# Layer 1: group-norm statistics of the next batch moved ahead and spectrum evacuation moved to ScalarE in `forward`; the `mix` pipeline deepened by one frequency with split weight loads

A Trainium2 kernel in raw Bass, reviewed for correctness before it was run.

## The reference

~~~python
import numpy as np
import jax
import jax.numpy as jnp
def _softmax(x, axis=-1):
    return jax.nn.softmax(x, axis=axis)
def _gelu(x):
    return jax.nn.gelu(x, approximate=True)
def _silu(x):
    return jax.nn.silu(x)
def _sigmoid(x):
    return jax.nn.sigmoid(x)
def _layernorm(x, axis=-1, eps=1e-5):
    m = jnp.mean(x, axis=axis, keepdims=True)
    v = jnp.var(x, axis=axis, keepdims=True)
    return (x - m) / jnp.sqrt(v + eps)
def _scatter_add(tgt, idx, src, axis=0):
    return tgt.at[idx].add(src)
def _segment_sum(src, seg, n):
    return jax.ops.segment_sum(src, seg, n)
kernel_name = 'mk_conv_preact_d2_conv_nchw512_d85425'
def setup_inputs(seed: int = 0):
    np.random.seed(seed)
    _w = jnp.asarray
    def _rec_inputs():
        import jax
        import jax.numpy as jnp
        _gk = jax.random.key(seed)
        x = -0.000125 + 0.9999 * jax.random.normal(jax.random.fold_in(_gk, 1), (16, 512, 64, 64), jnp.float32)
        return x
    x = _rec_inputs()
    def _L0_conv_setup():
        import jax, jax.numpy as jnp
        import numpy as np
        B, C, H, W, K = (16, 512, 64, 64, 7)
        LN_EPS = 1e-05
        key = jax.random.key(seed)
        ks = jax.random.split(key, 6)
        x = jax.random.normal(ks[0], (B, C, H, W), dtype=jnp.float32)
        K_w = jax.random.normal(ks[1], (K * K, C), dtype=jnp.float32) * 0.02
        K_b = jnp.zeros((K * K,), dtype=jnp.float32)
        conv0_w = jax.random.normal(ks[2], (C, C), dtype=jnp.float32) * 0.02
        conv0_b = jnp.zeros((C,), dtype=jnp.float32)
        ln_w = jnp.ones((C, K, K), dtype=jnp.float32)
        ln_b = jnp.zeros((C, K, K), dtype=jnp.float32)
        conv1_w = jax.random.normal(ks[3], (C, C), dtype=jnp.float32) * 0.02
        conv1_b = jnp.zeros((C,), dtype=jnp.float32)
        return {'x': x, 'K_w': K_w, 'K_b': K_b, 'conv0_w': conv0_w, 'conv0_b': conv0_b, 'ln_w': ln_w, 'ln_b': ln_b, 'conv1_w': conv1_w, 'conv1_b': conv1_b}
    _L0_conv_all = _L0_conv_setup()
    _L0_conv_in = {k: v for k, v in _L0_conv_all.items() if k in ('K_w', 'K_b', 'conv0_w', 'conv0_b', 'ln_w', 'ln_b', 'conv1_w', 'conv1_b', )}
    del _L0_conv_all
    def _L1_conv_setup():
        import jax, jax.numpy as jnp
        import numpy as np
        IN_CH = OUT_CH = M1 = M2 = 64
        B, S1, S2 = (16, 512, 64)
        key = jax.random.key(seed)
        kx, k1, k2 = jax.random.split(key, 3)
        scale = 1.0 / (IN_CH * OUT_CH)
        x = jax.random.normal(kx, (B, S1, S2, M2), dtype=jnp.float32)
        weights1 = scale * jax.random.normal(k1, (IN_CH, OUT_CH, M1, M2), dtype=jnp.float32)
        weights2 = scale * jax.random.normal(k2, (IN_CH, OUT_CH, M1, M2), dtype=jnp.float32)
        return {'x': x, 'weights1': weights1, 'weights2': weights2}
    _L1_conv_all = _L1_conv_setup()
    _L1_conv_in = {k: v for k, v in _L1_conv_all.items() if k in ('weights1', 'weights2', )}
    del _L1_conv_all
    return {
        "x": x,
        "L0_conv_K_w": _L0_conv_in["K_w"],
        "L0_conv_K_b": _L0_conv_in["K_b"],
        "L0_conv_conv0_w": _L0_conv_in["conv0_w"],
        "L0_conv_conv0_b": _L0_conv_in["conv0_b"],
        "L0_conv_ln_w": _L0_conv_in["ln_w"],
        "L0_conv_ln_b": _L0_conv_in["ln_b"],
        "L0_conv_conv1_w": _L0_conv_in["conv1_w"],
        "L0_conv_conv1_b": _L0_conv_in["conv1_b"],
        "L1_conv_weights1": _L1_conv_in["weights1"],
        "L1_conv_weights2": _L1_conv_in["weights2"],
    }
def reference(x, L0_conv_K_w, L0_conv_K_b, L0_conv_conv0_w, L0_conv_conv0_b, L0_conv_ln_w, L0_conv_ln_b, L0_conv_conv1_w, L0_conv_conv1_b, L1_conv_weights1, L1_conv_weights2):
    import jax
    import jax.numpy as jnp
    def _L0_conv_ref(x, K_w, K_b, conv0_w, conv0_b, ln_w, ln_b, conv1_w, conv1_b):
        import jax, jax.numpy as jnp
        import numpy as np
        B, C, H, W, K = (16, 512, 64, 64, 7)
        LN_EPS = 1e-05
        b, c, h, w = x.shape
        kk = K_w.shape[0]
        k = int(round(kk ** 0.5))
        hw = h * w
        query = x.reshape(b, c, hw)
        key = jnp.einsum('bchw,oc->bohw', x, K_w) + K_b[None, :, None, None]
        key = key.reshape(b, kk, hw).transpose(0, 2, 1)
        key = jax.nn.softmax(key, axis=1)
        filters = jnp.einsum('bcn,bnk->bck', query, key).reshape(b, c, k, k)
        filters = jnp.einsum('bcij,oc->boij', filters, conv0_w) + conv0_b[None, :, None, None]
        mean = jnp.mean(filters, axis=(1, 2, 3), keepdims=True)
        var = jnp.var(filters, axis=(1, 2, 3), keepdims=True)
        filters = (filters - mean) * jax.lax.rsqrt(var + LN_EPS)
        filters = filters * ln_w[None] + ln_b[None]
        filters = jax.nn.relu(filters)
        filters = jnp.einsum('bcij,oc->boij', filters, conv1_w) + conv1_b[None, :, None, None]
        wgt = filters.reshape(b * c, 1, k, k)
        x_r = x.reshape(1, b * c, h, w)
        pad = k // 2
        out = jax.lax.conv_general_dilated(x_r, wgt, window_strides=(1, 1), padding=[(pad, pad), (pad, pad)], feature_group_count=b * c, dimension_numbers=('NCHW', 'OIHW', 'NCHW'))
        return out.reshape(b, c, h, w)
    def _L1_conv_ref(x, weights1, weights2):
        import jax, jax.numpy as jnp
        import numpy as np
        IN_CH = OUT_CH = M1 = M2 = 64
        B, S1, S2 = (16, 512, 64)
        in_ch, out_ch, m1, m2 = weights1.shape
        b, s1 = (x.shape[0], x.shape[1])
        x_ft = jnp.fft.fft2(x.astype(jnp.complex64))
        w1 = weights1.astype(jnp.complex64)
        w2 = weights2.astype(jnp.complex64)
        out1 = jnp.einsum('bixy,ioxy->boxy', x_ft[:, :m1, :m2, :], w1)
        out2 = jnp.einsum('bixy,ioxy->boxy', x_ft[:, -m1:, :m2, :], w2)
        pad = jnp.zeros((b, s1 - 2 * m1, m2, out_ch), dtype=jnp.complex64)
        out_ft = jnp.concatenate([out1, pad, out2], axis=1)
        return jnp.real(jnp.fft.ifft2(out_ft)).astype(jnp.float32)
    def _gn(v, G=32, eps=1e-5):
        B_, C_, H_, W_ = v.shape
        g = v.reshape(B_, G, C_ // G, H_, W_)
        m = jnp.mean(g, axis=(2, 3, 4), keepdims=True)
        s = jnp.var(g, axis=(2, 3, 4), keepdims=True)
        return ((g - m) / jnp.sqrt(s + eps)).reshape(v.shape)
    def _ln_c(v, eps=1e-6):
        m = jnp.mean(v, axis=1, keepdims=True)
        s = jnp.var(v, axis=1, keepdims=True)
        return (v - m) / jnp.sqrt(s + eps)
    def _ln_t(v, eps=1e-5):
        m = jnp.mean(v, axis=-1, keepdims=True)
        s = jnp.var(v, axis=-1, keepdims=True)
        return (v - m) / jnp.sqrt(s + eps)
    def _to_tokens(v):
        B_, C_, H_, W_ = v.shape
        return v.reshape(B_, C_, H_ * W_).transpose(0, 2, 1)
    def _from_tokens(t, like):
        B_, C_, H_, W_ = like.shape
        return t.transpose(0, 2, 1).reshape(B_, C_, H_, W_)
    x = x + _L0_conv_ref(_gn(x), L0_conv_K_w, L0_conv_K_b, L0_conv_conv0_w, L0_conv_conv0_b, L0_conv_ln_w, L0_conv_ln_b, L0_conv_conv1_w, L0_conv_conv1_b)
    x = x + _L1_conv_ref(_gn(x), L1_conv_weights1, L1_conv_weights2)
    return x
_drawn_inputs = setup_inputs
def setup_inputs(seed=0):
    import zlib
    import numpy as np
    out = dict(_drawn_inputs(seed))
    spreads = {'L0_conv_K_b': (0.0, 2.0),
     'L0_conv_conv0_b': (0.0, 0.1),
     'L0_conv_ln_w': (1.0, 0.2),
     'L0_conv_ln_b': (0.0, 0.1),
     'L0_conv_conv1_b': (0.0, 0.1)}
    factors = {'L1_conv_weights1': 200.0, 'L1_conv_weights2': 200.0}
    for name, (base, spread) in spreads.items():
        noise = np.random.default_rng([zlib.crc32(name.encode()), seed]).standard_normal(out[name].shape)
        drawn = base * np.exp(spread * noise) if base else spread * noise
        out[name] = jnp.asarray(drawn.astype(out[name].dtype))
    for name, factor in factors.items():
        out[name] = (out[name] * factor).astype(out[name].dtype)
    return out
~~~

## The kernel before

This version passed the check below.

Parts that the change does not touch are left out, as marked.

~~~python
import numpy as np
from contextlib import ExitStack
import concourse.bass as bass
from concourse import mybir
from concourse.alu_op_type import AluOpType as ALU
F32 = mybir.dt.float32
ACT = mybir.ActivationFunctionType
AX = mybir.AxisListType
P = 128
B, C, H, W = 16, 512, 64, 64
HW = H * W
K = 7
TAPS = K * K
PAD = K // 2
T = C // P
GN_EPS = 1e-5
LN_EPS = 1e-5
GN_CH = 16
EROWS = 8
KBLK = H // EROWS + 1
WP = W + 2 * PAD
ERUN = KBLK * WP
XCH = EROWS * ERUN
COPIES = 4
LOADED = 2
QCH = P // (COPIES * EROWS)
QUADS = P // (QCH * EROWS)
SLOTS = QCH * QUADS
G = C // SLOTS
JQ = 2
BAND = 3 * EROWS - 1
BROW = COPIES * BAND * JQ
WIN = 2 * EROWS * JQ
XR = 4
WR = 4
GH = G // 2
TK = 64
HALF = HW // 2
NB = 512
PE_AT = {0: ["mean"], 1: ["var"], 3: ["logit_bias", "logits0"], 4: ["logits1", "logits2"],
# ... lines 41 to 44 left out
DVE_AT = {0: ["group_mean"], 1: ["group_var"], 2: ["group_rstd"], 3: ["logit_bias", "logits0"],
# ... lines 46 to 50 left out
STATS_AT = 24
XP_AT = {1 + 2 * u: u for u in range(2 * T)}
EXP_AT = 7
ROOT_AT, LN_ROOT_AT = 1, 21
BORDER_AT = {4 + 2 * u: u for u in range(2 * T)}
IMAGE_AT = 18
BAND_AT = 25
BANDS_IN = 27
AHEAD = 2
EXPAND_AHEAD = 3
ETURN_AT = [9, 11, 13, 15]
def layer0(nc, x_in, y_out, xpad, band, kw_t, k_b, c0_t, c0_b, c1_t, c1_b, ln_w, ln_b, consts, batches):
    with ExitStack() as ctx:
        def sb(name, shape):
            return ctx.enter_context(nc.sbuf_tensor(name, shape, F32))
        def sem(name):
            return ctx.enter_context(nc.semaphore(name))
# ... lines 68 to 117 left out
        def bank(name):
            return ctx.enter_context(nc.psum_tensor(name, [P, NB], F32))
# ... lines 120 to 171 left out
        NCONST = 16 * 17
        RIMS = 7
        block = ctx.enter_context(nc.Block())
        def over_batches(eng, body, peeled=1):
            body(None)
            if batches > peeled:
# ... lines 178 to 247 left out
        def _(pool):
# ... lines 249 to 295 left out
            def body(b):
                conv, a = plan(b)
                for g in range(G):
                    if conv and g + EXPAND_AHEAD < G:
                        expand(b, g + EXPAND_AHEAD)
                    elif a is not None and g + EXPAND_AHEAD >= G:
                        expand(a, g + EXPAND_AHEAD - G)
                    if a is not None:
                        prep_at(a, g)
            pool.sem_inc(expanded, 2)
            nc.gpsimd.memset(xp[:], 0.0).then_inc(pads_set, 1)
            pool.wait_ge(pads_set, 1)
            for u in range(2 * T):
                load_image(0, u)
            over_batches(pool, body, peeled=2)
        @block.scalar
        def _(act):
# ... lines 313 to 316 left out
            def pad_copy(b, u):
                t, half = divmod(u, 2)
                act.wait_ge(x_in_s[t], b * 32 + 32)
                if u >= 2 or not (isinstance(b, int) and b == 0):
                    act.wait_ge(xp_stored[half], b * (16 * T) + 16 * t)
                src = xt[:, t, :].rearrange("p (k h w) -> p h k w", h=EROWS, w=W)
                for lo, hi, k in ((0, 4, 0),) if half == 0 else ((4, EROWS - PAD, 0), (EROWS - PAD, EROWS, 1)):
                    rows = src[:, 0:EROWS - PAD] if k == 0 else src[:, EROWS - PAD:EROWS]
                    rows = rows[:, ::-1][:, lo - (EROWS - PAD) * k:hi - (EROWS - PAD) * k]
                    ins = nc.scalar.copy(xp[:, lo:hi, k:k + KBLK - 1, PAD:PAD + W], rows)
                ins.then_inc(x_padded, 1)
            def evacuate(b, g):
                s = (g // 2) % 2
                act.wait_ge(step_done, b * G + g + 1 + XR)
                if g == 0:
                    act.wait_ge(pe_step["cbias"], b + 1)
                    act.wait_ge(evacuated, b * G + 2)
                    nc.scalar.copy(cbias[:], bias_ps[:, 0:G]).then_inc(cbias_set, 1)
                    act.wait_ge(cbias_set, b + 1)
                if g % 2 == 0:
# ... lines 337 to 339 left out
            def prep_at(b, g):
# ... lines 341 to 348 left out
                if g in ETURN_AT:
                    r = ETURN_AT.index(g)
                    act.wait_ge(pe_step["eturn"], 4 * b + r + 1)
                    if r >= 2:
                        act.wait_ge(pe_step["taps"], b * 16 + 4 * (r - 1))
                    nc.scalar.copy(e_t[:, r % 2, :], eturn_ps[:]).then_inc(act_eturn, 1)
                if g == LN_ROOT_AT:
                    act.wait_ge(s_lnvar, b + 1)
                    nc.scalar.activation(ln_s[:, 3:4], ln_s[:, 2:3], ACT.Sqrt).then_inc(act_root, 1)
            def body(b):
                conv, a = plan(b)
                for g in range(G):
                    if conv:
                        evacuate(b, g)
                    if a is not None:
                        prep_at(a, g)
            over_batches(act, body)
            for s in range(2):
                act.wait_ge(stored[s], batches * 16 * EROWS * G // 4 + 16)
        @block.vector
        def _(dve):
# ... lines 370 to 389 left out
            def stats_end(b):
                settle()
                dve.sem_inc(passed, 1)
                for t in range(T):
                    done(v.bn_aggr(mv[:, t, :], stats[:, t].rearrange("p i s -> p (i s)")))
# ... lines 395 to 441 left out
            def total(b):
                dve.wait_ge(pe_step["total"], b + 1)
                v.reciprocal(rsum[:], tot_ps).then_inc(s_rsum, 1)
            def turned(b, k):
                for i in (2 * k, 2 * k + 1):
                    dve.wait_ge(pe_step["xturn"], 32 * b + i + 1)
# ... lines 448 to 461 left out
            def conv0(b):
# ... lines 463 to 466 left out
                settle()
                dve.sem_inc(passed, 1)
                v.bn_aggr(fmv[:], fstat[:]).then_inc(s_fmv, 1)
            def ln_mean(b):
# ... lines 471 to 529 left out
            for i in range(16):
                pieces[f"turned{i}"] = lambda b, i=i: turned(b, i)
            chunks = T * HW // NB
            per_step = chunks // (G - STATS_AT)
            def body(b):
                conv, a = plan(b)
                if a is None:
                    more = False
                else:
                    more = not (isinstance(a, int) and a == batches - 1)
                    n[0], base[0] = 0, a * DVE_STEPS + chunks + T
                for g in range(G):
                    if conv and g + AHEAD < G:
                        shift(b, g + AHEAD)
                    elif a is not None and g + AHEAD >= G:
                        shift(a, g + AHEAD - G)
                    if a is not None:
                        for name in DVE_AT.get(g, ()):
                            pieces[name](a)
                    if more and g >= STATS_AT:
                        for i in range(per_step):
                            stats_of(a + 1, per_step * (g - STATS_AT) + i)
                        if g == G - 1:
                            stats_end(a + 1)
                if more:
                    assert n[0] == DVE_STEPS, n
            for i in range(chunks):
                stats_of(0, i)
            stats_end(0)
            over_batches(dve, body, peeled=2)
        @block.tensor
        def _(pe):
# ... lines 562 to 564 left out
            def conv_step(b, g, s):
# ... lines 566 to 570 left out
                for jq in range(JQ):
                    for q in range(QUADS):
                        lhs = ws[:, g % WR, q, s].rearrange("p c (e q) -> p (c e) q", q=JQ)[:, :, jq]
                        rhs = xs[:, g % XR, q, :].rearrange("p (k w) -> p k w", w=WP)[
                            :, s:s + KBLK - 1, COPIES * jq:COPIES * jq + W]
                        ins = mm(out[32 * q:32 * q + 32, :], lhs, rhs, start=s == 0 and jq == 0, stop=s == 1 and jq == JQ - 1)
                if s == 1:
                    ins.then_inc(step_done, 1)
            def mean_(b):
                pe.wait_ge(s_stat, b + 1)
                mm(mean_ps, group_avg[:], mv[:, :, 0], start=True, stop=True).then_inc(pe_step["mean"], 1)
            def var_(b):
                pe.wait_ge(s_dev, b + 1)
                mm(var_ps, group_avg[:], dev[:], start=True, stop=True).then_inc(pe_step["var"], 1)
# ... lines 585 to 606 left out
            def gather(b, i):
                if i < 16 and i % 4 == 0:
                    if i:
                        pe.wait_ge(act_eturn, 4 * b + i // 4)
# ... lines 611 to 652 left out
            def bias_fold(b):
                pe.wait_ge(s_fmask, b + 1)
                if not (isinstance(b, int) and b == 0):
                    pe.wait_ge(cbias_set, b)
                for t in range(T):
                    ins = mm(bias_ps[:, 0:G], slot_sel[:, t, :], fmask[:, t, :], start=t == 0, stop=t == T - 1)
                ins.then_inc(pe_step["cbias"], 1)
            steps = {"mean": mean_, "var": var_, "logit_bias": logit_bias, "peer_max": peer_max, "total": total,
                     "taps": taps, "ln_mean": ln_mean, "ln_var": ln_var, "bias_fold": bias_fold,
                     "conv0": lambda b: dense(b, c0, fil, fil2_ps, s_fil, pe_step["conv0"]),
# ... lines 663 to 667 left out
            def body(b):
                conv, a = plan(b)
                for g in range(G):
                    work = PE_AT.get(g, ()) if a is not None else ()
                    if conv:
                        conv_step(b, g, 0)
# ... lines 674 to 680 left out
DVE_STEPS = 84
# ... lines 682 to 709 left out
FCH = 64
HALFK = H // 2 + 1
SGRP = FCH // GN_CH
RI = 2
SPEC = W * RI
KQ = 16
def forward(nc, y_out, spec, consts, batches):
    with ExitStack() as ctx:
        def sb(name, shape):
            return ctx.enter_context(nc.sbuf_tensor(name, shape, F32))
        def sem(name):
            return ctx.enter_context(nc.semaphore(name))
        img = sb("img", [P, 2, FCH, W])
        zh = sb("zh", [P, 2, 2, FCH, HALFK])
        xh = sb("xh", [P, 2, HALFK, SPEC])
        half_avg = sb("half_avg", [P, P])
        fh = sb("fh", [P, RI, 2 * HALFK])
        fw = sb("fw", [P, SPEC])
        st = sb("st", [P, SGRP, 2, 6])
        mv = sb("mv1", [P, SGRP, 2])
# ... lines 730 to 735 left out
        h_ps = [ctx.enter_context(nc.psum_tensor(f"h_ps{i}", [P, NB], F32)) for i in range(2)]
        w_ps = [ctx.enter_context(nc.psum_tensor(f"w_ps{i}", [P, NB], F32)) for i in range(2)]
        s_ps = ctx.enter_context(nc.psum_tensor("s_ps", [P, NB], F32))
        consts_in = sem("f_consts_in")
        img_in = [sem("img_in0"), sem("img_in1")]
        img_used = sem("img_used")
        s_stat, s_dev, s_var, s_root, s_norm = (sem("f_" + n) for n in ("stat", "dev", "var", "root", "norm"))
        pe_mean, pe_var = sem("f_pe_mean"), sem("f_pe_var")
        h_done = sem("h_done")
        zh_done = sem("zh_done")
        w_done = sem("w_done")
        xh_done = sem("xh_done")
        spec_out = sem("spec_out")
        spec_free = sem("spec_free")
        dve_step = sem("f_dve_step")
        passed = sem("f_passed")
        NH = FCH // 4
        NW = HALFK // 3
        STEPS = 20
        block = ctx.enter_context(nc.Block())
        def pairs(eng, body):
            with eng.Fori(0, batches // 2) as i:
                for k in range(2):
                    body(2 * i + k, k, 2 * i)
        @block.sync
        def _(sp):
            for dst, src in ((half_avg, consts["half_avg"]), (fh, consts["fh"]), (fw, consts["fw"])):
                sp.dma_start(dst[:], src).then_inc(consts_in, 16)
            def body(b, k, b0):
                sp.wait_ge(img_used, b + 1)
                for blk in range(2):
                    lo = blk * (C - FCH)
                    sp.dma_start(img[FCH * blk:FCH * (blk + 1), k], y_out[b, lo:lo + FCH].rearrange("c h w -> h c w")
                                 ).then_inc(img_in[k], 16)
            pairs(sp, body)
        @block.gpsimd
        def _(pool):
            def body(b, k, b0):
                pool.wait_ge(xh_done, b * NW + NW + 2)
                pool.dma_start(spec[:, :, b, :].rearrange("k c s -> c k s"), xh[:, k]).then_inc(spec_out, 16)
                pool.wait_ge(spec_out, b * 16 + 16)
                pool.sem_inc(spec_free, 1)
            pairs(pool, body)
        @block.vector
        def _(dve):
            v = nc.vector
            counts = []
            def body(b, k, b0):
# ... lines 784 to 787 left out
                def settle():
                    dve.wait_ge(dve_step, b * STEPS + n[0])
                dve.wait_ge(img_in[k], b0 * 16 + 32)
                flat = img[:, k].rearrange("p c w -> p (c w)")
                size = GN_CH * W
# ... lines 793 to 795 left out
                settle()
                dve.sem_inc(passed, 1)
                for g in range(SGRP):
                    done(v.bn_aggr(mv[:, g, :], st[:, g].rearrange("p i s -> p (i s)")))
# ... lines 800 to 811 left out
                dve.wait_ge(s_root, b + 1)
                dve.wait_ge(s_norm, b * SGRP + 1)
                done(v.reciprocal(rstd[:], root[:]))
                settle()
                done(v.tensor_tensor(newt[:], rstd[:], rstd[:], ALU.mult))
                dve.wait_ge(s_var, b + 1)
                settle()
                done(v.tensor_tensor(newt[:], newt[:], var[:], ALU.mult))
                settle()
                done(v.tensor_scalar(newt[:], newt[:], -0.5, 1.5, ALU.mult, ALU.add))
                settle()
                v.tensor_tensor(rstd[:], rstd[:], newt[:], ALU.mult).then_inc(dve_step, 1)
                n[0] += 1
                settle()
                for g in range(SGRP):
                    part = flat[:, size * g:size * (g + 1)]
                    v.tensor_scalar(part, part, mean[:, g:g + 1], rstd[:, g:g + 1], ALU.subtract, ALU.mult).then_inc(s_norm, 1)
                counts.append(n[0])
                for i in range(NW):
                    dve.wait_ge(w_done, b * NW + i + 2)
                    if i == 0:
                        dve.wait_ge(spec_free, b + 1)
                    v.tensor_copy(xh[:, k, 3 * i:3 * i + 3, :].rearrange("p k s -> p (k s)"), w_ps[(k * NW + i) % 2][:, 0:3 * SPEC]
                                  ).then_inc(xh_done, 1)
            dve.sem_inc(xh_done, 2)
            dve.sem_inc(s_norm, 1)
            dve.sem_inc(spec_free, 2)
            pairs(dve, body)
            assert counts[0] == STEPS, counts
        @block.scalar
        def _(act):
            act.sem_inc(zh_done, 2)
            def body(b, k, b0):
                act.wait_ge(s_var, b + 1)
                nc.scalar.activation(root[:], var[:], ACT.Sqrt).then_inc(s_root, 1)
                for i in range(NH):
                    act.wait_ge(h_done, b * NH + i + 1)
                    if i == 0:
                        act.wait_ge(w_done, b0 * NW + 1)
                    src = h_ps[i % 2][:, 0:4 * 2 * HALFK].rearrange("p (c g k) -> p c g k", c=4, g=2)
                    nc.scalar.copy(zh[:, k, :, 4 * i:4 * i + 4, :].rearrange("p g c k -> p c g k"), src).then_inc(zh_done, 1)
            pairs(act, body)
        @block.tensor
        def _(pe):
            mm = nc.tensor.matmul
            pe.wait_ge(consts_in, 48)
            pe.sem_inc(img_used, 2)
            def body(b, k, b0):
                pe.wait_ge(s_stat, b + 1)
                mm(s_ps[:, 0:SGRP], half_avg[:], mv[:, :, 0], start=True, stop=True).then_inc(pe_mean, 1)
                pe.wait_ge(s_dev, b + 1)
                mm(s_ps[:, SGRP:2 * SGRP], half_avg[:], dev[:], start=True, stop=True).then_inc(pe_var, 1)
                pe.wait_ge(s_norm, b * SGRP + SGRP + 1)
                for i in range(NH):
                    pe.wait_ge(zh_done, b * NH + i + 1)
                    for c in range(4):
                        for r in range(RI):
                            ins = mm(h_ps[i % 2][FCH * r:FCH * r + FCH, 2 * HALFK * c:2 * HALFK * (c + 1)],
                                     img[:, k, 4 * i + c, :], fh[:, r, :], start=True, stop=True)
                    ins.then_inc(h_done, 1)
                pe.wait_ge(h_done, b * NH + NH)
                pe.sem_inc(img_used, 1)
                pe.wait_ge(zh_done, b * NH + NH + 2)
                for i in range(NW):
                    pe.wait_ge(xh_done, b * NW + i + 1)
                    for j in range(3):
                        lhs = zh[:, k].rearrange("p g c k -> p (g c) k")[:, :, 3 * i + j]
                        ins = mm(w_ps[(k * NW + i) % 2][:, SPEC * j:SPEC * (j + 1)], lhs, fw[:], start=True, stop=True)
                    ins.then_inc(w_done, 1)
            pe.sem_inc(w_done, 1)
            pairs(pe, body)
def mix(nc, w1, w2, spec, mixed, cols, consts, batches):
    with ExitStack() as ctx:
        def sb(name, shape):
            return ctx.enter_context(nc.sbuf_tensor(name, shape, F32))
        def sem(name):
            return ctx.enter_context(nc.semaphore(name))
        rows_a = sb("rows_a", [P, 2, FCH, 2 * W])
        rows_b = sb("rows_b", [P, 2, FCH, 2 * W])
        even = sb("even", [P, 2, KQ, 2 * FCH])
        xk = sb("xk", [P, 2, batches, W, RI])
        xr = sb("xr", [P, 2, W, RI, batches])
        yk = sb("yk", [P, W // 4, P])
        yt = sb("yt", [P, batches * P])
        zt = sb("zt", [P, batches * P])
        gw = sb("gw", [P, P])
        m_ps = [ctx.enter_context(nc.psum_tensor(f"m_ps{i}", [P, NB], F32)) for i in range(2)]
        c_ps = [ctx.enter_context(nc.psum_tensor(f"c_ps{i}", [P, NB], F32)) for i in range(2)]
        consts_in = sem("m_consts_in")
        cleared = sem("m_cleared")
        w_in = [sem("w_in0"), sem("w_in1")]
        w0_in = sem("w0_in")
        xk_in = [sem("xk_in0"), sem("xk_in1")]
        turned = sem("m_turned")
        even_parts = sem("even_parts")
        even_done = sem("even_done")
        mixed_done = sem("mixed_done")
        y_copied = sem("y_copied")
        y_out = sem("y_out")
        yt_in = sem("yt_in")
        passed = sem("m_passed")
        c_done = sem("c_done")
        c_copied = sem("c_copied")
        z_out = sem("z_out")
        NC = batches * P // NB
        RB = RI * batches
        block = ctx.enter_context(nc.Block())
        def frequencies(eng, body):
            body(0, 0, 1, True)
            with eng.Fori(0, HALFK // 4) as i:
                for j in range(4):
                    body(4 * i + 1 + j, (1 + j) % 2, j // 2, j % 2 == 0)
        @block.sync
        def _(sp):
            sp.dma_start(gw[:], consts["gw"]).then_inc(consts_in, 16)
            for blk, w in ((0, w1), (1, w2)):
                sp.dma_start(rows_a[FCH * blk:FCH * (blk + 1), 1, :, 0:W], w[:, :, 0, :]).then_inc(w0_in, 16)
            def load_rows(kx, ring):
                for blk, w in ((0, w1), (1, w2)):
                    part = slice(FCH * blk, FCH * (blk + 1))
                    sp.dma_start(rows_a[part, ring].rearrange("p o (r w) -> p o r w", r=2), w[:, :, bass.ds(kx, 2), :]
                                 ).then_inc(w_in[ring], 16)
                    sp.dma_start(rows_b[part, ring].rearrange("p o (r w) -> p o r w", r=2), w[:, :, bass.ds(H - 1 - kx, 2), :]
                                 ).then_inc(w_in[ring], 16)
            def load_spec(kx, par):
                sp.dma_start(xk[:, par], spec[kx].rearrange("c b (k r) -> c b k r", r=RI)).then_inc(xk_in[par], 16)
            def load_mixed(kx):
                sp.dma_start(yt[:], mixed[kx].rearrange("s b c -> s (b c)")).then_inc(yt_in, 16)
            load_spec(0, 0)
            load_rows(1, 0)
            load_spec(1, 1)
            with sp.Fori(0, HALFK // 4 - 1) as i:
                for j in range(4):
                    kx = 4 * i + 1 + j
                    if j % 2 == 0:
                        sp.wait_ge(even_done, 4 * kx)
                        load_rows(kx + 2, 1 - j // 2)
                    sp.wait_ge(turned, kx)
                    load_spec(kx + 1, j % 2)
                    sp.wait_ge(y_out, kx * 128)
                    sp.sem_inc(passed, 1)
                    sp.wait_ge(c_done, kx * NC)
                    load_mixed(kx - 1)
            for kx in range(HALFK - 4, HALFK + 1):
                if kx == HALFK - 4:
                    sp.wait_ge(even_done, 4 * kx)
                    load_rows(kx + 2, 1)
                if kx + 1 < HALFK:
                    sp.wait_ge(turned, kx)
                    load_spec(kx + 1, (kx + 1) % 2)
                sp.wait_ge(y_out, kx * 128)
                sp.sem_inc(passed, 1)
                sp.wait_ge(c_done, kx * NC)
                load_mixed(kx - 1)
        @block.vector
        def _(dve):
            v = nc.vector
            v.memset(even[:], 0.0).then_inc(cleared, 1)
            dve.wait_ge(cleared, 1)
            def body(kx, par, ring, first):
                a_row, b_row = (0, 1) if first else (1, 0)
                a, bb = rows_a[:, ring], rows_b[:, ring]
                if isinstance(kx, int):
                    dve.wait_ge(w0_in, 32)
                    bb, b_row = a, 0
                elif first:
                    dve.wait_ge(w_in[ring], 16 * (kx - 1 - 2 * ring) + 64)
                a = a[:, :, W * a_row:W * (a_row + 1)]
                bb = bb[:, :, W * b_row:W * (b_row + 1)]
                for i in range(W // KQ):
                    dve.wait_ge(mixed_done, 4 * kx + i + 3)
                    for blk in range(2):
                        part = slice(FCH * blk, FCH * (blk + 1))
                        out = even[part, i % 2, :, FCH * blk:FCH * (blk + 1)].rearrange("p k o -> p o k")
                        top = W - KQ * i
                        if i == 0:
                            v.tensor_tensor(out[:, :, 0:1], a[part, :, 0:1], bb[part, :, 0:1], ALU.add).then_inc(even_parts, 1)
                            v.tensor_tensor(out[:, :, 1:KQ], a[part, :, 1:KQ], bb[part, :, W - KQ + 1:W][:, :, ::-1], ALU.add
                                            ).then_inc(even_parts, 1)
                        else:
                            v.tensor_tensor(out, a[part, :, KQ * i:KQ * (i + 1)], bb[part, :, top - KQ + 1:top + 1][:, :, ::-1],
                                            ALU.add).then_inc(even_parts, 1)
                    dve.wait_ge(even_parts, 10 * kx + 2 * i + 4)
                    dve.sem_inc(even_done, 1)
            frequencies(dve, body)
        @block.scalar
        def _(act):
            act.sem_inc(y_copied, 2)
            act.sem_inc(c_copied, 2)
            def turn(kx, par):
                act.wait_ge(xk_in[par], (kx - par) * 8 + 16)
                act.wait_ge(mixed_done, 4 * kx)
                nc.scalar.copy(xr[:, par], xk[:, par].rearrange("p b k r -> p k r b")).then_inc(turned, 1)
            def mix_out(kx):
                for i in range(4):
                    act.wait_ge(mixed_done, 4 * kx + i + 1 + 4)
                    if i == 0:
                        act.wait_ge(y_out, kx * 128)
                    nc.scalar.copy(yk[:, 4 * i:4 * i + 4].rearrange("p s c -> p (s c)"), m_ps[i % 2][:]
                                   ).then_inc(y_copied, 1)
                act.wait_ge(y_copied, 4 * kx + 4 + 2)
                dst = mixed[kx].rearrange("(s q r) b c -> q r b s c", q=4, r=RI)
                for q in range(4):
                    for r in range(RI):
                        p0 = q * 32 + r * batches
                        act.dma_start(dst[q, r], yk[p0:p0 + batches]).then_inc(y_out, 16)
            def inverse_out(kx):
                for i in range(NC):
                    act.wait_ge(c_done, kx * NC + i + 1 + NC)
                    if i == 0:
                        act.wait_ge(z_out, kx * 32)
                    nc.scalar.copy(zt[:, NB * i:NB * (i + 1)], c_ps[i % 2][:]).then_inc(c_copied, 1)
                act.wait_ge(c_copied, kx * NC + NC + 2)
                dst = cols.rearrange("w r b c -> w r (b c)")
                act.dma_start(dst[:, kx, :], zt[0:W]).then_inc(z_out, 16)
                im = H + (kx > 0) if isinstance(kx, int) and kx in (0, HALFK - 1) else H // 2 + kx
                act.dma_start(dst[:, im, :], zt[W:2 * W]).then_inc(z_out, 16)
            turn(0, 0)
            mix_out(0)
            turn(1, 1)
            mix_out(1)
            inverse_out(0)
            with act.Fori(1, HALFK // 2 - 1) as i:
                for j in range(2):
                    turn(2 * i + j, j)
                    mix_out(2 * i + j)
                    inverse_out(2 * i + j - 1)
            for kx in range(HALFK - 3, HALFK):
                turn(kx, kx % 2)
                mix_out(kx)
                inverse_out(kx - 1)
            inverse_out(HALFK - 1)
            act.wait_ge(z_out, HALFK * 32)
        @block.tensor
        def _(pe):
            mm = nc.tensor.matmul
            pe.wait_ge(consts_in, 16)
            pe.wait_ge(cleared, 1)
            pe.sem_inc(mixed_done, 4)
            pe.sem_inc(c_done, NC)
            def products(kx, par):
                pe.wait_ge(turned, kx + 1)
                for i in range(4):
                    pe.wait_ge(even_done, 4 * kx + i + 1)
                    pe.wait_ge(y_copied, 4 * kx + i + 1)
                    for s in range(4):
                        for q in range(4):
                            kw = 16 * i + 4 * s + q
                            lhs = xr[:, par, kw].rearrange("p r b -> p (r b)")
                            ins = mm(m_ps[i % 2][32 * q:32 * q + RB, P * s:P * (s + 1)], lhs, even[:, i % 2, kw % KQ, :],
                                     start=True, stop=True)
                    ins.then_inc(mixed_done, 1)
            def inverse(kx):
                pe.wait_ge(yt_in, 16 * kx + 16)
                for i in range(NC):
                    pe.wait_ge(c_copied, kx * NC + i + 1)
                    mm(c_ps[i % 2][:], gw[:], yt[:, NB * i:NB * (i + 1)], start=True, stop=True).then_inc(c_done, 1)
            products(0, 0)
            with pe.Fori(0, HALFK // 2) as i:
                for j in range(2):
                    products(2 * i + 1 + j, 1 - j)
                    inverse(2 * i + j)
            inverse(HALFK - 1)
def backward(nc, y_out, cols, consts, batches):
    with ExitStack() as ctx:
        def sb(name, shape):
            return ctx.enter_context(nc.sbuf_tensor(name, shape, F32))
        def sem(name):
            return ctx.enter_context(nc.semaphore(name))
        zb = sb("zb", [P, 2, W // 2, P])
        xb = sb("xb", [P, 2, HW])
        gh = sb("gh", [P, P])
        ps = [ctx.enter_context(nc.psum_tensor(f"d_ps{i}", [P, NB], F32)) for i in range(4)]
        consts_in = sem("b_consts_in")
        zb_in = [sem("zb_in0"), sem("zb_in1")]
        xb_in = [sem("xb_in0"), sem("xb_in1")]
        d_done = sem("d_done")
        added = sem("added")
        outs = [sem("outs0"), sem("outs1")]
        ND = W // 2 // 4
        block = ctx.enter_context(nc.Block())
        def pairs(eng, body):
            with eng.Fori(0, batches // 2) as i:
                for k in range(2):
                    body(2 * i + k, k, 2 * i)
        @block.sync
        def _(sp):
            sp.dma_start(gh[:], consts["gh"]).then_inc(consts_in, 16)
            for k in range(2):
                sp.sem_inc(outs[k], 16)
            def body(b, k, b0):
                src = cols[:, 0:H, b, :].rearrange("(u v) r c -> v r u c", v=2)
                for v in range(2):
                    if v == 0:
                        sp.wait_ge(added, b * ND - ND + 4 + 2 * ND)
                    sp.dma_start(zb[H * v:H * (v + 1), k], src[v]).then_inc(zb_in[k], 16)
                sp.wait_ge(outs[k], b0 * 16 + 16)
                for blk in range(2):
                    lo = blk * (C - FCH)
                    sp.dma_start(xb[FCH * blk:FCH * (blk + 1), k], y_out[b, lo:lo + FCH].rearrange("c h w -> c (h w)")
                                 ).then_inc(xb_in[k], 16)
            pairs(sp, body)
        @block.tensor
        def _(pe):
            pe.wait_ge(consts_in, 16)
            def body(b, k, b0):
                pe.wait_ge(zb_in[k], b0 * 16 + 32)
                for i in range(ND):
                    pe.wait_ge(added, b * ND + i + 1 + 2 * ND)
                    for j in range(4):
                        ins = nc.tensor.matmul(ps[i % 4][:, P * j:P * (j + 1)], zb[:, k, 4 * i + j, :], gh[:], start=True, stop=True)
                    ins.then_inc(d_done, 1)
            pairs(pe, body)
        @block.vector
        def _(dve):
            dve.sem_inc(added, 4 + 2 * ND)
            def body(b, k, b0):
                dve.wait_ge(xb_in[k], b0 * 16 + 32)
                img = xb[:, k].rearrange("p (h w) -> p w h", w=W)
                for i in range(ND):
                    dve.wait_ge(d_done, b * ND + i + 1)
                    cols_ = img[:, 8 * i:8 * i + 8, :]
                    nc.vector.tensor_tensor(cols_, ps[i % 4][:].rearrange("p (w h) -> p w h", w=8), cols_, ALU.add).then_inc(added, 1)
            pairs(dve, body)
        @block.scalar
        def _(act):
            def body(b, k, b0):
                act.wait_ge(added, b * ND + ND + 4 + 2 * ND)
                for blk in range(2):
                    lo = blk * (C - FCH)
                    act.dma_start(y_out[b, lo:lo + FCH].rearrange("c h w -> c (h w)"), xb[FCH * blk:FCH * (blk + 1), k]
                                  ).then_inc(outs[k], 16)
            pairs(act, body)
            for k in range(2):
                act.wait_ge(outs[k], 16 * batches + 16)
def layer1_constants():
    f = np.float32
    n = np.arange(H)
    turn = (n[:, None] * n[None]) % H
    cos, sin = np.cos(2 * np.pi * turn / H), np.sin(2 * np.pi * turn / H)
    cos[turn == H // 4] = cos[turn == 3 * H // 4] = 0
    sin[turn == H // 2] = 0
    fh = np.zeros((2, H, RI, 2, HALFK))
    for g in range(2):
        fh[g, :, 0, g], fh[g, :, 1, g] = cos[:, :HALFK], -sin[:, :HALFK]
    fw = np.zeros((RI, W, W, RI))
    fw[0, :, :, 0], fw[1, :, :, 0], fw[0, :, :, 1], fw[1, :, :, 1] = cos, sin, -sin, cos
    gw = np.zeros((W, RI, RI, W))
    gw[:, 0, 0], gw[:, 1, 0], gw[:, 0, 1], gw[:, 1, 1] = cos, -sin, sin, cos
    rows = np.zeros((H, H))
    rows[:HALFK] = 2 * cos[:HALFK]
    rows[0] /= 2
    rows[HALFK - 1] /= 2
    rows[HALFK:] = -2 * sin[1:HALFK - 1]
    rows /= 2 * HW
    gh = np.zeros((2, H, 2, H))
    gh[0, :, 0], gh[1, :, 1] = rows, rows
    half = np.zeros((P, P))
    half[:FCH, :FCH] = half[FCH:, FCH:] = 1 / FCH
    return {"half_avg": half.astype(f), "fh": fh.reshape(P, RI, 2 * HALFK).astype(f), "fw": fw.reshape(P, SPEC).astype(f),
            "gw": gw.reshape(P, P).astype(f), "gh": gh.reshape(P, P).astype(f)}
def build(nc, ap, out, consts):
    def scratch(name, shape):
        return nc.dram_tensor(name, shape, F32).ap()
    layer0(nc, ap["x"], out, scratch("xpad", [B, G * SLOTS * XCH]), scratch("band", [B, G * SLOTS * BROW]),
           ap["kw_t"], ap["k_b"], ap["c0_t"], ap["c0_b"], ap["c1_t"], ap["c1_b"], ap["ln_w"], ap["ln_b"], consts, B)
    spec = scratch("spec", [HALFK, P, B, SPEC])
    mixed = scratch("mixed", [HALFK, SPEC, B, P])
    cols = scratch("cols", [W, H + 2, B, P])
    forward(nc, out, spec, consts, B)
    mix(nc, ap["w1"], ap["w2"], spec, mixed, cols, consts, B)
    backward(nc, out, cols, consts, B)
_OUT = ((B, C, H, W), "float32")
def kernel(x, L0_conv_K_w, L0_conv_K_b, L0_conv_conv0_w, L0_conv_conv0_b, L0_conv_ln_w, L0_conv_ln_b,
           L0_conv_conv1_w, L0_conv_conv1_b, L1_conv_weights1, L1_conv_weights2):
    import concourse.bacc as bacc
    from concourse.bass_utils import run_bass_kernel_spmd
    arrays = {"x": x, "w1": L1_conv_weights1, "w2": L1_conv_weights2}
    arrays.update(layer0_layouts(*(np.asarray(a) for a in (
        L0_conv_K_w, L0_conv_K_b, L0_conv_conv0_w, L0_conv_conv0_b, L0_conv_ln_w, L0_conv_ln_b,
# ... lines 1192 to 1196 left out
    ap = {n[3:]: nc.dram_tensor(n, a.shape, F32, kind="ExternalInput").ap() for n, a in arrays.items()}
    out = nc.dram_tensor("out", _OUT[0], F32, kind="ExternalOutput").ap()
# ... lines 1199 to 1202 left out
~~~

## The change

In `forward`, TensorE computes the next batch's mean and variance inside the current batch's H-transform, and ScalarE takes the next root there. ScalarE also takes over the copies of `w_ps` into `xh`, so VectorE can run ahead to the next image. In `mix`, turning, mixing and the inverse transform are spread one frequency further apart, with the inverse two frequencies behind the products. The spectrum is loaded two frequencies ahead, and each pair of weight rows is loaded one half per frequency, to even out DMA traffic.

~~~diff
--- before.py
+++ after.py
@@ -751,13 +751,16 @@
         passed = sem("f_passed")
         NH = FCH // 4
         NW = HALFK // 3
         STEPS = 20
+        MEAN_CHUNK, VAR_CHUNK, ROOT_CHUNK = 9, 12, 14
         block = ctx.enter_context(nc.Block())
-        def pairs(eng, body):
-            with eng.Fori(0, batches // 2) as i:
+        def pairs(eng, body, ahead=0):
+            with eng.Fori(0, batches // 2 - ahead) as i:
                 for k in range(2):
                     body(2 * i + k, k, 2 * i)
+            for b in range(batches - 2 * ahead, batches):
+                body(b, b % 2, b - b % 2)
         @block.sync
         def _(sp):
             for dst, src in ((half_avg, consts["half_avg"]), (fh, consts["fh"]), (fw, consts["fw"])):
                 sp.dma_start(dst[:], src).then_inc(consts_in, 16)
@@ -826,50 +829,61 @@
                 for g in range(SGRP):
                     part = flat[:, size * g:size * (g + 1)]
                     v.tensor_scalar(part, part, mean[:, g:g + 1], rstd[:, g:g + 1], ALU.subtract, ALU.mult).then_inc(s_norm, 1)
                 counts.append(n[0])
-                for i in range(NW):
-                    dve.wait_ge(w_done, b * NW + i + 2)
-                    if i == 0:
-                        dve.wait_ge(spec_free, b + 1)
-                    v.tensor_copy(xh[:, k, 3 * i:3 * i + 3, :].rearrange("p k s -> p (k s)"), w_ps[(k * NW + i) % 2][:, 0:3 * SPEC]
-                                  ).then_inc(xh_done, 1)
-            dve.sem_inc(xh_done, 2)
             dve.sem_inc(s_norm, 1)
-            dve.sem_inc(spec_free, 2)
             pairs(dve, body)
             assert counts[0] == STEPS, counts
         @block.scalar
         def _(act):
             act.sem_inc(zh_done, 2)
-            def body(b, k, b0):
+            act.sem_inc(xh_done, 2)
+            act.sem_inc(spec_free, 2)
+            def take_root(b):
                 act.wait_ge(s_var, b + 1)
                 nc.scalar.activation(root[:], var[:], ACT.Sqrt).then_inc(s_root, 1)
+            def body(b, k, b0):
                 for i in range(NH):
                     act.wait_ge(h_done, b * NH + i + 1)
                     if i == 0:
                         act.wait_ge(w_done, b0 * NW + 1)
                     src = h_ps[i % 2][:, 0:4 * 2 * HALFK].rearrange("p (c g k) -> p c g k", c=4, g=2)
                     nc.scalar.copy(zh[:, k, :, 4 * i:4 * i + 4, :].rearrange("p g c k -> p c g k"), src).then_inc(zh_done, 1)
-            pairs(act, body)
+                    if i == ROOT_CHUNK and not (isinstance(b, int) and b == batches - 1):
+                        take_root(b + 1)
+                for i in range(NW):
+                    act.wait_ge(w_done, b * NW + i + 2)
+                    if i == 0:
+                        act.wait_ge(spec_free, b + 1)
+                    nc.scalar.copy(xh[:, k, 3 * i:3 * i + 3, :].rearrange("p k s -> p (k s)"), w_ps[(k * NW + i) % 2][:, 0:3 * SPEC]
+                                   ).then_inc(xh_done, 1)
+            take_root(0)
+            pairs(act, body, 1)
         @block.tensor
         def _(pe):
             mm = nc.tensor.matmul
             pe.wait_ge(consts_in, 48)
             pe.sem_inc(img_used, 2)
-            def body(b, k, b0):
+            def mean_(b):
                 pe.wait_ge(s_stat, b + 1)
                 mm(s_ps[:, 0:SGRP], half_avg[:], mv[:, :, 0], start=True, stop=True).then_inc(pe_mean, 1)
+            def var_(b):
                 pe.wait_ge(s_dev, b + 1)
                 mm(s_ps[:, SGRP:2 * SGRP], half_avg[:], dev[:], start=True, stop=True).then_inc(pe_var, 1)
+            def body(b, k, b0):
                 pe.wait_ge(s_norm, b * SGRP + SGRP + 1)
+                more = not (isinstance(b, int) and b == batches - 1)
                 for i in range(NH):
                     pe.wait_ge(zh_done, b * NH + i + 1)
                     for c in range(4):
                         for r in range(RI):
                             ins = mm(h_ps[i % 2][FCH * r:FCH * r + FCH, 2 * HALFK * c:2 * HALFK * (c + 1)],
                                      img[:, k, 4 * i + c, :], fh[:, r, :], start=True, stop=True)
                     ins.then_inc(h_done, 1)
+                    if i == MEAN_CHUNK and more:
+                        mean_(b + 1)
+                    if i == VAR_CHUNK and more:
+                        var_(b + 1)
                 pe.wait_ge(h_done, b * NH + NH)
                 pe.sem_inc(img_used, 1)
                 pe.wait_ge(zh_done, b * NH + NH + 2)
                 for i in range(NW):
@@ -878,9 +892,11 @@
                         lhs = zh[:, k].rearrange("p g c k -> p (g c) k")[:, :, 3 * i + j]
                         ins = mm(w_ps[(k * NW + i) % 2][:, SPEC * j:SPEC * (j + 1)], lhs, fw[:], start=True, stop=True)
                     ins.then_inc(w_done, 1)
             pe.sem_inc(w_done, 1)
-            pairs(pe, body)
+            mean_(0)
+            var_(0)
+            pairs(pe, body, 1)
 def mix(nc, w1, w2, spec, mixed, cols, consts, batches):
     with ExitStack() as ctx:
         def sb(name, shape):
             return ctx.enter_context(nc.sbuf_tensor(name, shape, F32))
@@ -925,45 +941,49 @@
         def _(sp):
             sp.dma_start(gw[:], consts["gw"]).then_inc(consts_in, 16)
             for blk, w in ((0, w1), (1, w2)):
                 sp.dma_start(rows_a[FCH * blk:FCH * (blk + 1), 1, :, 0:W], w[:, :, 0, :]).then_inc(w0_in, 16)
-            def load_rows(kx, ring):
-                for blk, w in ((0, w1), (1, w2)):
-                    part = slice(FCH * blk, FCH * (blk + 1))
-                    sp.dma_start(rows_a[part, ring].rearrange("p o (r w) -> p o r w", r=2), w[:, :, bass.ds(kx, 2), :]
-                                 ).then_inc(w_in[ring], 16)
-                    sp.dma_start(rows_b[part, ring].rearrange("p o (r w) -> p o r w", r=2), w[:, :, bass.ds(H - 1 - kx, 2), :]
-                                 ).then_inc(w_in[ring], 16)
+            def load_rows(kx, ring, blk):
+                w = (w1, w2)[blk]
+                part = slice(FCH * blk, FCH * (blk + 1))
+                sp.dma_start(rows_a[part, ring].rearrange("p o (r w) -> p o r w", r=2), w[:, :, bass.ds(kx, 2), :]
+                             ).then_inc(w_in[ring], 16)
+                sp.dma_start(rows_b[part, ring].rearrange("p o (r w) -> p o r w", r=2), w[:, :, bass.ds(H - 1 - kx, 2), :]
+                             ).then_inc(w_in[ring], 16)
             def load_spec(kx, par):
                 sp.dma_start(xk[:, par], spec[kx].rearrange("c b (k r) -> c b k r", r=RI)).then_inc(xk_in[par], 16)
             def load_mixed(kx):
                 sp.dma_start(yt[:], mixed[kx].rearrange("s b c -> s (b c)")).then_inc(yt_in, 16)
-            load_spec(0, 0)
-            load_rows(1, 0)
-            load_spec(1, 1)
-            with sp.Fori(0, HALFK // 4 - 1) as i:
-                for j in range(4):
-                    kx = 4 * i + 1 + j
+            def step(kx, j):
+                peeled = isinstance(kx, int)
+                if not peeled or kx + 2 < HALFK:
+                    sp.wait_ge(turned, kx + 1)
+                    sp.sem_inc(passed, 1)
+                    load_spec(kx + 2, (j + 1) % 2)
+                if not peeled or 1 <= kx < HALFK - 2:
+                    first = kx - j % 2
                     if j % 2 == 0:
                         sp.wait_ge(even_done, 4 * kx)
-                        load_rows(kx + 2, 1 - j // 2)
-                    sp.wait_ge(turned, kx)
-                    load_spec(kx + 1, j % 2)
-                    sp.wait_ge(y_out, kx * 128)
+                        sp.sem_inc(passed, 1)
+                    load_rows(first + 2, 1 - j // 2, j % 2)
+                if not peeled or kx >= 2:
+                    sp.wait_ge(y_out, (kx - 1) * 128)
                     sp.sem_inc(passed, 1)
-                    sp.wait_ge(c_done, kx * NC)
-                    load_mixed(kx - 1)
-            for kx in range(HALFK - 4, HALFK + 1):
-                if kx == HALFK - 4:
-                    sp.wait_ge(even_done, 4 * kx)
-                    load_rows(kx + 2, 1)
-                if kx + 1 < HALFK:
-                    sp.wait_ge(turned, kx)
-                    load_spec(kx + 1, (kx + 1) % 2)
-                sp.wait_ge(y_out, kx * 128)
-                sp.sem_inc(passed, 1)
-                sp.wait_ge(c_done, kx * NC)
-                load_mixed(kx - 1)
+                    sp.wait_ge(c_done, (kx - 1) * NC)
+                    sp.sem_inc(passed, 1)
+                    load_mixed(kx - 2)
+            load_spec(0, 0)
+            for blk in range(2):
+                load_rows(1, 0, blk)
+            load_spec(1, 1)
+            step(0, 3)
+            for kx in range(1, 5):
+                step(kx, kx - 1)
+            with sp.Fori(1, HALFK // 4 - 1) as i:
+                for j in range(4):
+                    step(4 * i + 1 + j, j)
+            for kx in range(HALFK - 4, HALFK + 2):
+                step(kx, (kx - 1) % 4)
         @block.vector
         def _(dve):
             v = nc.vector
             v.memset(even[:], 0.0).then_inc(cleared, 1)
@@ -1025,23 +1045,23 @@
                 dst = cols.rearrange("w r b c -> w r (b c)")
                 act.dma_start(dst[:, kx, :], zt[0:W]).then_inc(z_out, 16)
                 im = H + (kx > 0) if isinstance(kx, int) and kx in (0, HALFK - 1) else H // 2 + kx
                 act.dma_start(dst[:, im, :], zt[W:2 * W]).then_inc(z_out, 16)
+            def step(kx, par):
+                if not isinstance(kx, int) or kx + 1 < HALFK:
+                    turn(kx + 1, 1 - par)
+                mix_out(kx)
+                if not isinstance(kx, int) or kx >= 2:
+                    inverse_out(kx - 2)
             turn(0, 0)
-            mix_out(0)
-            turn(1, 1)
-            mix_out(1)
-            inverse_out(0)
-            with act.Fori(1, HALFK // 2 - 1) as i:
+            for kx in range(4):
+                step(kx, kx % 2)
+            with act.Fori(2, HALFK // 2) as i:
                 for j in range(2):
-                    turn(2 * i + j, j)
-                    mix_out(2 * i + j)
-                    inverse_out(2 * i + j - 1)
-            for kx in range(HALFK - 3, HALFK):
-                turn(kx, kx % 2)
-                mix_out(kx)
-                inverse_out(kx - 1)
-            inverse_out(HALFK - 1)
+                    step(2 * i + j, j)
+            step(HALFK - 1, 0)
+            for kx in range(HALFK - 2, HALFK):
+                inverse_out(kx)
             act.wait_ge(z_out, HALFK * 32)
         @block.tensor
         def _(pe):
             mm = nc.tensor.matmul
@@ -1065,14 +1085,17 @@
                 pe.wait_ge(yt_in, 16 * kx + 16)
                 for i in range(NC):
                     pe.wait_ge(c_copied, kx * NC + i + 1)
                     mm(c_ps[i % 2][:], gw[:], yt[:, NB * i:NB * (i + 1)], start=True, stop=True).then_inc(c_done, 1)
-            products(0, 0)
-            with pe.Fori(0, HALFK // 2) as i:
+            for kx in range(2):
+                products(kx, kx)
+            with pe.Fori(1, HALFK // 2) as i:
                 for j in range(2):
-                    products(2 * i + 1 + j, 1 - j)
-                    inverse(2 * i + j)
-            inverse(HALFK - 1)
+                    products(2 * i + j, j)
+                    inverse(2 * i + j - 2)
+            products(HALFK - 1, 0)
+            for kx in range(HALFK - 3, HALFK):
+                inverse(kx)
 def backward(nc, y_out, cols, consts, batches):
     with ExitStack() as ctx:
         def sb(name, shape):
             return ctx.enter_context(nc.sbuf_tensor(name, shape, F32))
~~~

## The check

The check is the build for the chip, then a run in the instruction-level simulator with its race detector on. The run must end, and the outputs must be finite and agree with the reference within bounds. The ways it can end:

A. it passes
B. a data race: two accesses to the same memory (SBUF, PSUM or DRAM) that nothing orders, a PSUM bank conflict among them
C. a semaphore race: a wait that different increments can meet, or an increment or clear that is not ordered with a wait and can change what the wait sees
D. deadlock or hang: instructions wait on each other for ever, whether the build finds the cycle, the simulator stops, or the run times out
E. NaN or inf turns up in an output or on the way
F. wrong values: finite, but they differ from the reference by more than the check allows
G. a read of memory that was never written or still holds another tile's data, or an access out of bounds
H. the build refuses the kernel: no space, an operand or instruction that the hardware rules do not allow, or a check of the builder such as low-precision accumulation
I. the chip stops the program with an error

## The review, before the run

Numbers used: 16 batches, NH=16, NW=11, SGRP=4, HALFK=33, NC=4.

**forward, VectorE running ahead (most exposed).** VectorE no longer stalls on `w_done`, so batch b+1's small tiles could overwrite batch b's.
- `mean`: the normalisation of b reads it. Its next write needs the result of `mean_(b+1)`, which TensorE issues after `pe.wait_ge(s_norm, b * SGRP + SGRP + 1)`. The order carries through `pe_mean`.
- `rstd`: `dve.wait_ge(s_norm, b * SGRP + 1)` covers all earlier normalisations.
- `mv`, `dev`: their PE readers finish before the `pe_mean` and `pe_var` results that VectorE consumes.
- `var`, `root`: ordered by `s_root` and `s_var`, and VectorE settles its own reads.
- `s_ps`: `mean_(b+1)` comes after `s_norm` of b, so VectorE's read of b's variance is over. The matmuls use `start=True, stop=True`, so nothing accumulates across the interleaving.
- `img`: a slot is reloaded only after `img_used`, which follows `h_done` of that batch.

The hidden VectorE lines are unchanged. Their `STEPS` count of 20 fits three `done` operations between the aggregation and the root.

**forward, cycles.** PE chunk 9 waits for statistics of b+1, which need only the image (free after b-1) and VectorE past b. Chunk 12 waits `s_dev`, which needs `pe_mean`. ScalarE at chunk 14 waits `s_var`, which needs PE past chunk 12. Chunk 12 needs only ScalarE copies through chunk 10. ScalarE then does 11 `w_ps` copies in the order PE produces them. No cycle.

**forward, counts.**
- `xh_done` and `spec_free` get their initial 2 from ScalarE, now the engine that writes `xh`. PE's `b * NW + i + 1` leaves two banks in flight. The pool's `b * NW + NW + 2` needs every copy of b.
- `spec_free >= b + 1` means batch b-2 is stored, which matches two `xh` slots.
- Trips: `Fori(0, 7)` covers batches 0–13, then 14 and 15 are peeled. Roots and means run 0–15 once each, since only b=15 skips. With `ahead=0` the trailing range is empty.

**mix, SP.**
- `step` runs for 0, 1–4, 5–28 in the loop, then 29–34.
- Spectrum: 0 and 1 up front, then kx+2 for kx 0–30. `turned >= kx + 1` proves `xk` of kx was consumed, and `(j + 1) % 2` is kx's parity.
- Rows: odd kx loads half 0 and even kx half 1 of the same pair into ring `1 - j // 2`, for pairs 3 to 31. Four DMAs add 64 per pair, as VectorE's wait expects. `even_done >= 4 * kx` at odd kx covers both halves; ring 0 reloaded at 3 and 4 was last read at 2. At kx=1 the same wait covers row 0, which sits in ring 1.
- `load_mixed(kx - 2)`: `y_out >= (kx - 1) * 128` means `mix_out` 0..kx-2 landed. `mix_out(kx-1)` cannot add early, since it waits for that value itself. `c_done >= (kx - 1) * NC`, with 4 initial, means inverse(kx-3) has finished with `yt`.

**mix, ScalarE and PE.**
- `turn` 0–32, `mix_out` 0–32 and `inverse_out` 0–30 plus 31 and 32 each run once. `products` 0, 1, 2–31, 32 and `inverse` 0–29, 30–32 match.
- `turn(kx+1)` waits `mixed_done >= 4(kx+1)`, so products(kx-1) have released that `xr` slot.
- `inverse(kx)` stalls after two chunks until `inverse_out(kx)`, which follows `mix_out(kx+2)`. PE issues products(kx+2) before that inverse, so the order agrees.
- products(kx+1) at odd kx+1 need half 1 from SP step(kx), which first waits only for turn(kx) from ScalarE step(kx-1).
- Tail: SP step 34 needs `y_out` 4224 and `c_done` 132, both reached.
- The special `cols` rows for 0 and 32 stay with integer kx; the loop covers 2–29.

**Numerics and build.** The moved copy stays fp32 with the same shape and PSUM source. Dynamic indices stay in range: row pairs up to 31, `spec` up to 32. No new tiles or banks.

Least trust: VectorE's write of `mean` for b+1, ordered through PE's `s_norm` wait and `pe_mean`.

A 89%, B 4%, C 2%, D 3%, E 0.3%, F 0.7%, G 0.4%, H 0.5%, I 0.1%.

Forecast: A.

## The result

The version passed the check.

## An earlier try

An earlier version of this change deadlocked:

~~~text
DeadlockException: Deadlock detected!
simulate(): machine quiescent with 5 timeline(s) still parked — deadlock:
  core 0 I-7970: parked on SemWait { wait: SyncWait { sync_type: semaphore, id: 197, ant_name: Some("c_done"), wait_mode: sem_ge_imm, wait_value: Some(124), wait_reg: None }, receive_overhead_ns: 0 }
  core 0 I-8446: parked on SemWait { wait: SyncWait { sync_type: semaphore, id: 192, ant_name: Some("mixed_done"), wait_mode: sem_ge_reg, wait_value: None, wait_reg: Some("Activation_tmp_8442") }, receive_overhead_ns: 4 }
  core 0 I-8872: parked on SemWait { wait: SyncWait { sync_type: semaphore, id: 191, ant_name: Some("even_done"), wait_mode: sem_ge_reg, wait_value: None, wait_reg: Some("PE_tmp_8869") }, receive_overhead_ns: 12 }
  core 0 I-9089: parked on SemWait { wait: SyncWait { sync_type: semaphore, id: 96, ant_name: Some("barrier_Pool_Activation_PE_DVE_SP_gather"), wait_mode: sem_ge_imm, wait_value: Some(4), wait_reg: None }, receive_overhead_ns: 8 }
  core 0 I-9766: parked on SemWait { wait: SyncWait { sync_type: semaphore, id: 185, ant_name: Some("w_in1"), wait_mode: sem_ge_reg, wait_value: None, wait_reg: Some("DVE_tmp_8018") }, receive_overhead_ns: 11 }
[cut]
~~~

From that version to this one:

~~~diff
--- before.py
+++ after.py
@@ -953,19 +953,19 @@
                 sp.dma_start(xk[:, par], spec[kx].rearrange("c b (k r) -> c b k r", r=RI)).then_inc(xk_in[par], 16)
             def load_mixed(kx):
                 sp.dma_start(yt[:], mixed[kx].rearrange("s b c -> s (b c)")).then_inc(yt_in, 16)
             def step(kx, j):
                 peeled = isinstance(kx, int)
                 if not peeled or kx + 2 < HALFK:
                     sp.wait_ge(turned, kx + 1)
                     sp.sem_inc(passed, 1)
                     load_spec(kx + 2, (j + 1) % 2)
-                if not peeled or 1 <= kx < HALFK - 3:
+                if not peeled or 1 <= kx < HALFK - 2:
                     first = kx - j % 2
                     if j % 2 == 0:
                         sp.wait_ge(even_done, 4 * kx)
                         sp.sem_inc(passed, 1)
                     load_rows(first + 2, 1 - j // 2, j % 2)
                 if not peeled or kx >= 2:
                     sp.wait_ge(y_out, (kx - 1) * 128)
                     sp.sem_inc(passed, 1)
                     sp.wait_ge(c_done, (kx - 1) * NC)
~~~

## Which parts matter

Each of these was run through the same check:

- the change without its part at lines 929 to 965 (from `def load_rows(kx, ring):`) of the kernel before: passed the check

## Why

The one place that the runs decide is the split weight load in `mix`. Each row pair now arrives as two halves: `load_rows(first + 2, 1 - j // 2, j % 2)` brings half 0 at an odd `kx` and half 1 at the next even one. A half is two DMAs of 16, so a pair adds 64 to its `w_in`.

In the last peeled range, `range(HALFK - 4, HALFK + 2)` with HALFK 33, kx runs 29 to 34. Trip 29 loads half 0 of pair 31 into ring 1, and trip 30 must load half 1. The bound `1 <= kx < HALFK - 2` admits both 29 and 30. Ring 1 receives pairs 3, 7, ..., 31, which is 8 × 64 = 512. VectorE at kx 31 waits for 16 × (31 - 1 - 2) + 64 = 512.

The earlier try had `HALFK - 3`, which stops after 29. Ring 1 then ends at 480, and no later SP step loads rows. The parked list fits this count:
- VectorE is parked on `w_in1` at frequency 31. The register value is not printed; 512 is the count above.
- TensorE finished `products(30)` and `inverse(28)` and stands at `products(31)`, which needs `even_done` from VectorE.
- ScalarE finished `inverse_out(28)` and `turn(32)`. It stands at `mix_out(31)`, which needs `mixed_done` from `products(31)`.
- SP is at `wait_value: Some(124)` on `c_done`. That is (kx - 1) × 4 at kx 32. It needs `inverse(29)`, which TensorE issues after `products(31)`.
- The entry on the barrier semaphore waits for the others.

So all the others wait on VectorE, directly or in turn, and VectorE waits on a load that is never issued. It is a short count, not a crossed order.

The version without the new SP schedule also passed. So the deeper ScalarE and TensorE order in `mix`, together with the new `forward`, holds with the old loads as well. The split schedule is a separate part with its own tail.

The remaining places rest on reading and on the passing run.

- **`xk` slot.** `sp.wait_ge(turned, kx + 1)` proves that `turn(kx)` has read the slot before `load_spec(kx + 2, (j + 1) % 2)` writes it. A wait of `kx` would allow an overwrite during the read (not run).
- **`yt`.** `c_done` starts at 4, so `(kx - 1) * NC` means that `inverse(kx - 3)` is finished before `load_mixed(kx - 2)` replaces its input.
- **`rows` ring.** `sp.wait_ge(even_done, 4 * kx)` at odd kx means that frequencies through kx - 1 are built. The half loaded at kx + 1 goes to the same retired ring, so it needs no new wait.
- **Statistics in `forward`.** TensorE waits for `b * SGRP + SGRP + 1` on `s_norm` before `mean_(b + 1)`. Batch b's use of `mean` and of `s_ps` is therefore over before VectorE can get the next mean.
- **Chunk positions.** TensorE chunk 12 needs ScalarE copies through chunk 10. ScalarE enters `take_root(b + 1)` only after copy 14 of batch b. With the root after copy 12 and the variance at chunk 15, chunk 15 would need copy 13, which sits behind the root, and both would stop (not run).
- **`xh`.** ScalarE now makes both the initial `sem_inc(xh_done, 2)` and the copies. PE's `b * NW + i + 1` still allows two banks in flight.

The evidence does not settle how the `forward` part behaves alone, the new SP schedule with the old ScalarE and TensorE order, or whether any of it saves time. No run shown covers these.

## On a chip

The pass does not show that the split loads and the moved copies gain time, or that PSUM accesses stay apart under chip timing. The Trainium skill, page "PSUM — Partial Sum Buffer", says that two engines on one bank and quadrant at once raise an error and are not stalled, so for `h_ps` and `w_ps` the chip relies on the same `h_done`, `zh_done`, `w_done` and `xh_done` waits. No chip run is shown.

## The review in hindsight

The forecast was right. The step that mattered most is "odd kx loads half 0 and even kx half 1 of the same pair into ring `1 - j // 2`, for pairs 3 to 31. Four DMAs add 64 per pair, as VectorE's wait expects." That is the count on which the earlier try failed.

The review gave the result without the tail sum. Trips 29 and 30, and 512 against VectorE's last wait, would have shown why the bound must admit trip 30, as `HALFK - 2` does.

Its least trusted place was VectorE's write of `mean`, where the ordering it gave does hold. The fragile spot in the shown runs was the peeled end of the row loads.

One step is thinner than it reads: "which first waits only for turn(kx)" leaves out that SP reaches that step after the previous step's waits on `y_out` and `c_done`. Those need `mix_out(kx-3)` and `inverse(kx-4)`, neither of which waits on `products(kx+1)`, so the conclusion stands.

## What to carry to other kernels

When one load is split into pieces issued on different trips, count the pieces of the last item through the peeled tail and compare the total with the last wait on its semaphore. A guard in the tail that was right for whole loads can drop the final piece. In a list of parked engines, look first for a wait whose increments were never issued, because the other waits may only follow from it.
